# A change to a kernel

A Trainium2 kernel in raw Bass. Each change is traced through the code before it is run; then its result is given, and at the end why.

## The inputs

From the reference program:

~~~python
kernel_name = 'mk_gnn_preln_d4_gnn_r32_b4c809'
~~~

The reference program's inputs, by name, type and shape:

~~~text
x: float32 [3125, 128]
src: int32 [53125]
dst: int32 [53125]
edge_attr_3: float32 [53125, 3]
edge_type_4: int32 [53125]
L0_gnn_Wq: float32 [128, 128]
L0_gnn_Wk: float32 [128, 128]
L0_gnn_Wv: float32 [128, 128]
L0_gnn_Wo: float32 [128, 128]
L0_gnn_bo: float32 [128]
L0_gnn_ln1_g: float32 [128]
L0_gnn_ln1_b: float32 [128]
L0_gnn_W1: float32 [128, 256]
L0_gnn_b1: float32 [256]
L0_gnn_W2: float32 [256, 128]
L0_gnn_b2: float32 [128]
L0_gnn_ln2_g: float32 [128]
L0_gnn_ln2_b: float32 [128]
L1_gnn_W1: float32 [128, 131]
L1_gnn_b1: float32 [128]
L1_gnn_W2: float32 [128, 256]
L1_gnn_b2: float32 [128]
L2_gnn_weights: float32 [4, 128, 128]
L3_gnn_W: float32 [4, 128, 128]
L3_gnn_attn_src: float32 [4, 4, 32]
L3_gnn_attn_dst: float32 [4, 4, 32]
L3_gnn_bias: float32 [128]
L3_gnn_ln_gamma: float32 [128]
L3_gnn_ln_beta: float32 [128]
~~~

## The kernel

This version passes the check below. Parts that the changes do not touch are left out, as marked.

~~~python
import numpy as np
# ... lines 2 to 8 stand in the diff
NB = -(-N // P)
NP = NB * P
NX = NP + P
E = 53125
G = 8
W = 96
M = -(-E // (2 * G * P)) * 2
T = M * G
EP = T * P
Q_MAX = -(-N // W)
H0 = 8
Z0 = H0 + 1
R, H3 = 4, 4
RH = R * H3
GN = 8
GW = 3
NG = NX // GN
GQ_MAX = -(-(-(-N // GN)) // GW)
GX = NG + GW * GQ_MAX + GW
# ... lines 28 to 34 stand in the diff
CHUNK = 512
EPS = 1e-5
def done(step):
    return step + 3
def prev_done(step):
    return step + 2
def free(step):
    return step + 1
def bc(ap, axis, shape):
    return ap.unsqueeze(axis).to_broadcast(shape)
def chunks():
    return [(lo, min(CHUNK, NP - lo)) for lo in range(0, NP, CHUNK)]
def chain(engine, semaphore):
    n = [0]
    def link(instruction):
        n[0] += 1
        instruction.then_inc(semaphore, 1)
        engine.wait_ge(semaphore, n[0])
    return link
class Names:
    pass
class Memory:
    def __init__(self, nc):
        self.nc, self.stack = nc, ExitStack()
        self.stage = f"{nc.next_id()}"
    def __enter__(self):
        return self
    def __exit__(self, *error):
        return self.stack.__exit__(*error)
    def sb(self, name, shape, dtype=F32):
# ... lines 65 to 72 stand in the diff
        return self.stack.enter_context(self.nc.Block())
def prepare(nc, d, r):
    with Memory(nc) as mem:
        macro_dst = mem.sb("macro_dst", [M, G * P], I32)
        tile_dst = mem.sb("tile_dst", [T // 4, 4, P], I32)
        macro_f = mem.sb("macro_f", [M, 2])
        macro_i = mem.sb("macro_i", [M, 2], I32)
        tile_f = mem.sb("tile_f", [T // 4, 4, 2])
        tile_i = mem.sb("tile_i", [T // 4, 4, 2], I32)
        macro_row = mem.sb("macro_row", [P, M, 2], I32)
        tile_row = mem.sb("tile_row", [P, T, 2], I32)
        macro_rf = mem.sb("macro_rf", [P, M, 2])
        tile_rf = mem.sb("tile_rf", [P, T, 2])
        span = mem.sb("span", [P, M])
        gspan = mem.sb("gspan", [P, T])
# ... lines 88 to 90 left out
        base_rows = mem.sb("base_rows", [BASE_ROWS // 2, 2, M], I16)
# ... lines 92 to 104 left out
        loaded, order, extremes, stored, back, iotas, key_done, zero_done, bases_made, base_out = map(
            mem.sem, ("loaded", "order", "extremes", "stored", "back", "iotas", "key_done", "zero_done", "bases_made", "base_out"))
        block = mem.block()
        @block.sync
        def _(sp):
# ... lines 110 to 128 left out
            sp.dma_start(r.base[:, :], d["base_table"].unsqueeze(0)).then_inc(base_out, 16)
# ... lines 130 to 134 left out
        def _(pool):
            for out, step in ((r.iota_w[:, :], 1), (r.iota_g[:, :], 1), (steps[:, :], W), (gsteps[:, :], GW),
                              (r.iota_r[:, :], 1), (iota_p[:, :], 1)):
                pool.iota(out, [[step, out.shape[1]]], base=0, channel_multiplier=0,
                          allow_small_or_imprecise_dtypes=True).then_inc(iotas, 1)
            pool.iota(offset[:, :], [[W, 2]], base=0, channel_multiplier=2 * W,
                      allow_small_or_imprecise_dtypes=True).then_inc(iotas, 1)
            pool.iota(iota_q[:, :], [[0, 1]], base=0, channel_multiplier=1,
                      allow_small_or_imprecise_dtypes=True).then_inc(iotas, 1)
        @block.vector
        def _(dve):
# ... lines 146 to 170 left out
            half = BASE_ROWS // 2
# ... lines 172 to 191 left out
def normalise(nc, r, src, out, relu=False, weight=None, shift=None, residual=None, load=()):
    with Memory(nc) as mem:
# ... lines 194 to 196 left out
        block = mem.block()
        shape = [P, NB, P]
        @block.sync
        def _(sp):
            for to, of in load:
                sp.dma_start(to, of).then_inc(loaded, 16)
            if load:
                sp.wait_ge(loaded, 16 * len(load))
# ... lines 205 to 228 left out
        def _(act):
            act.wait_ge(var_done, 1)
            act.activation(root[:, :], stat[:, :], ACT.Sqrt).then_inc(root_done, 1)
def turn(nc, r, src, out, scale=None, back=False, store=None):
    groups = [(b, min(4, NB - b)) for b in range(0, NB, 4)]
    with Memory(nc) as mem:
        scaled = mem.sb("scaled", [P, NP]) if scale is not None else None
        ps = [mem.ps(f"turned{k}") for k in range(2)]
        scale_done, turned, copied, stored = map(mem.sem, ("scale_done", "turned", "copied", "stored"))
        block = mem.block()
# ... lines 239 to 244 left out
        def _(pe):
            for n, (b, width) in enumerate(groups):
                if scale is not None:
                    pe.wait_ge(scale_done, n + 1)
                if n >= 2:
                    pe.wait_ge(copied, n - 1)
                for j in range(width):
                    last = pe.transpose(ps[n % 2][:, j * P:(j + 1) * P], source[:, (b + j) * P:(b + j + 1) * P], r.ident[:, :])
                last.then_inc(turned, 1)
        @block.scalar
        def _(act):
            for n, (b, width) in enumerate(groups):
                act.wait_ge(turned, n + 1)
                act.activation(out[:, b * P:(b + width) * P], ps[n % 2][:, 0:width * P], ACT.Copy).then_inc(copied, 1)
        @block.vector
        def _(dve):
            if scale is not None:
                for b, width in groups:
                    part = slice(b * P, (b + width) * P)
                    dve.tensor_tensor(scaled[:, part], src[:, part], scale[:, part], ALU.mult).then_inc(scale_done, 1)
        @block.sync
        def _(sp):
            if store is not None:
                for n, (b, width) in enumerate(groups):
                    sp.wait_ge(copied, n + 1)
                    sp.dma_start(store[b * P:(b + width) * P, :].rearrange("(b p) f -> p b f", p=P),
                                 out[:, b * P:(b + width) * P].rearrange("p (b f) -> p b f", f=P)).then_inc(stored, 16)
                sp.wait_ge(stored, 16 * len(groups))
def project(nc, left, right, out, load=(), add=None, stores=()):
    width = right[0].shape[1]
    with Memory(nc) as mem:
        ps = [mem.ps(f"product{k}") for k in range(4)]
        loaded, multiplied, copied, stored = map(mem.sem, ("loaded", "multiplied", "copied", "stored"))
        block = mem.block()
# ... lines 279 to 291 left out
        def _(pe):
            if load:
                pe.wait_ge(loaded, 16 * len(load))
            for b in range(NB):
                if b >= 4:
                    pe.wait_ge(copied, b - 3)
                for n, (lhs, rhs) in enumerate(zip(left, right)):
                    last = pe.matmul(ps[b % 4][:, 0:width], lhs[:, b * P:(b + 1) * P], rhs, start=n == 0, stop=n == len(left) - 1)
                last.then_inc(multiplied, 1)
        @block.vector
        def _(dve):
            if load:
                dve.wait_ge(loaded, 16 * len(load))
            for b in range(NB):
                dve.wait_ge(multiplied, b + 1)
                if add is None:
                    dve.tensor_copy(out[:, b, :], ps[b % 4][:, 0:width]).then_inc(copied, 1)
                else:
                    dve.tensor_tensor(out[:, b, :], ps[b % 4][:, 0:width], add(b), ALU.add).then_inc(copied, 1)
# ... lines 311 to 314 left out
    b.hot = mem.two("hot", [P, G, W])
    b.hot_done, b.seg_done, b.acc_done, b.unit_done, b.part_done = map(mem.sem, ("hot_done", "seg_done", "acc_done", "unit_done", "part_done"))
# ... lines 317 to 322 left out
def make_hot(dve, r, b, m, k, step, used=None):
# ... lines 324 to 331 left out
        last = pe.transpose(b.ps_t[:, j * P:(j + 1) * P], b.hot[k][:, j, :], r.ident[:, :])
# ... lines 333 to 337 left out
def load_window(sp, r, b, table, to, m, k, step, q):
    base = load_base(sp, r, m, q)
# ... lines 340 to 343 left out
def passes_loop(engine, r, credits, stages, each_pass=None, cycles=False, each_cycle=None):
    which = 1 if cycles else 0
# ... lines 346 to 389 left out
def attention_edges(nc, d, r):
    with Memory(nc) as mem:
# ... lines 392 to 399 left out
        msg = mem.two("msg", [P, G, P])
        ps_q = mem.ps("ps_q", [P, G * P])
# ... lines 402 to 404 left out
        rows_in = [mem.sem(f"rows_in{k}") for k in range(2)]
        prod_done, sum_done, clip_done, exp_done, msg_done, ticket, moved, ones_set, cleared = map(
            mem.sem, ("prod_done", "sum_done", "clip_done", "exp_done", "msg_done", "ticket", "moved", "ones_set", "cleared"))
        block = mem.block()
        @block.sync
        def _(sp):
            def load(m, k, pair, step, q):
                sp.wait_ge(prod_done, free(step))
                sp.dma_start(idx[k][:, :], d["src"][:, bass.ds(m * G, G)]).then_inc(idx_in[k], 16)
                load_window(sp, r, b, d["q_table"], [w[:, :] for w in q_win], m, k, step, q)
            passes_loop(sp, r, (), [(0, load)])
        @block.gpsimd
        def _(pool):
            def gather(m, k, pair, step, q):
                pool.wait_ge(idx_in[k], pair * 16 + 16)
                pool.wait_ge(msg_done, free(step))
                gather_rows(pool, kv[k], d["kv_table"], idx[k], rows_in[k], ticket)
            passes_loop(pool, r, (), [(0, gather)])
        @block.vector
        def _(dve):
# ... lines 425 to 430 left out
            def hot(m, k, pair, step, q):
# ... lines 432 to 445 left out
            def accumulate(m, k, pair, step, q):
                base = load_base(dve, r, m, q)
# ... lines 448 to 456 left out
        def _(act):
            act.wait_ge(ones_set, 2)
            def copy(m, k, pair, step, q):
                copy_hot(act, b, k, step)
            def exps(m, k, pair, step, q):
                act.wait_ge(clip_done, done(step))
                act.wait_ge(b.seg_done, free(step))
                act.activation(weight[k][:, :, 0:H0], clipped[k][:, :, :], ACT.Exp, scale=0.25).then_inc(exp_done, 1)
            passes_loop(act, r, (b.copy_done, exp_done), [(0, copy), (1, exps)])
# ... lines 466 to 484 left out
def attention_nodes(nc, d, r, mem0):
    with Memory(nc) as mem:
# ... lines 487 to 491 left out
        made, multiplied, order, inv_done, root_done = map(mem.sem, ("made", "multiplied", "order", "inv_done", "root_done"))
        block = mem.block()
        @block.gpsimd
        def _(pool):
# ... lines 496 to 498 left out
            pool.affine_select(out=head_rows[:, :], in_=head_rows[:, :], compare_op=ALU.is_ge, fill=0.0, base=0,
                               pattern=[[1, P]], channel_multiplier=-(P // H0)).then_inc(made, 1)
            pool.wait_ge(made, 3)
            pool.affine_select(out=head_rows[:, :], in_=head_rows[:, :], compare_op=ALU.is_ge, fill=0.0, base=P // H0 - 1,
                               pattern=[[-1, P]], channel_multiplier=P // H0).then_inc(made, 1)
            pool.affine_select(out=count_rows[:, :], in_=count_rows[:, :], compare_op=ALU.is_ge, fill=0.0, base=-H0,
                               pattern=[[0, P]], channel_multiplier=1).then_inc(made, 1)
        @block.tensor
        def _(pe):
            pe.wait_ge(made, 5)
            for n, (lo, width) in enumerate(chunks()):
                if n >= 2:
                    pe.wait_ge(inv_done, n - 1)
                pe.matmul(ps_h[n % 2][:, 0:width], head_rows[:, :], r.z[0:Z0, lo:lo + width], start=True, stop=True)
                pe.matmul(ps_c[n % 2][:, 0:width], count_rows[:, :], r.z[0:Z0, lo:lo + width], start=True, stop=True).then_inc(multiplied, 1)
        @block.vector
        def _(dve):
            link = chain(dve, order)
            for n, (lo, width) in enumerate(chunks()):
                k, part = n % 2, slice(lo, lo + width)
# ... lines 519 to 525 left out
            dve.sem_inc(root_done, 1)
        @block.scalar
        def _(act):
            act.wait_ge(root_done, 1)
            act.activation(r.root_count[:, :], r.inv_count[:, :], ACT.Sqrt)
def hidden(nc, r, src, weights, bias, out):
    with Memory(nc) as mem:
        ps = [mem.ps(f"ps{k}") for k in range(4)]
        multiplied, copied = map(mem.sem, ("multiplied", "copied"))
        block = mem.block()
        parts = [(half, lo, width) for lo, width in chunks() for half in range(2)]
        @block.tensor
        def _(pe):
            for n, (half, lo, width) in enumerate(parts):
                if n >= 4:
                    pe.wait_ge(copied, n - 3)
                pe.matmul(ps[n % 4][:, 0:width], weights[:, half * P:(half + 1) * P], src[:, lo:lo + width], start=True, stop=True).then_inc(multiplied, 1)
        @block.scalar
        def _(act):
            for n, (half, lo, width) in enumerate(parts):
                act.wait_ge(multiplied, n + 1)
                act.activation(out[half][:, lo:lo + width], ps[n % 4][:, 0:width], ACT.Relu, bias=bias[:, half:half + 1]).then_inc(copied, 1)
def attention_layer(nc, d, r):
# ... lines 549 to 555 left out
    with Memory(nc) as mem:
# ... lines 557 to 559 left out
        rows = mem.sb("rows", [P, 6, P])
        w_1, w_2, bias = mem.sb("w_1", [P, 2 * P]), mem.sb("w_2", [P, 2, P]), mem.sb("bias", [P, 2])
        ready = mem.sem("ready")
# ... lines 563 to 571 left out
        add_rows(nc, x1, rows[:, 3, :])
        project(nc, hid, [w_2[:, 0, :], w_2[:, 1, :]], x1, add=lambda b: x1[:, b, :])
        normalise(nc, r, x1[:, :, :], None, weight=rows[:, 4, :], shift=rows[:, 5, :], residual=r.x[:, :, :])
def add_rows(nc, to, row, load=()):
    with Memory(nc) as mem:
        loaded = mem.sem("loaded")
        added = mem.sem("added")
        block = mem.block()
        @block.sync
        def _(sp):
            for out, of in load:
                sp.dma_start(out, of).then_inc(loaded, 16)
            if load:
                sp.wait_ge(loaded, 16 * len(load))
        @block.vector
        def _(dve):
            if load:
                dve.wait_ge(loaded, 16 * len(load))
            dve.tensor_tensor(to[:, :, :], to[:, :, :], bc(row, 1, [P, NB, P]), ALU.add).then_inc(added, 1)
            dve.wait_ge(added, 1)
def mean_edges(nc, d, r, w_e):
    with Memory(nc) as mem:
        b = edge_buffers(mem, r, False)
        idx = mem.two("idx", [P, G], I32)
        rows = mem.two("rows", [P, G, P])
        attr = mem.two("attr", [3, G * P])
        pre = mem.two("pre", [P, G, P])
        msg = mem.two("msg", [P, G, P])
        ps_e = [mem.ps(f"ps_e{k}", [P, G * P]) for k in range(2)]
        ps_s = [mem.ps(f"ps_s{k}") for k in range(2)]
        idx_in = [mem.sem(f"idx_in{k}") for k in range(2)]
        rows_in = [mem.sem(f"rows_in{k}") for k in range(2)]
        attr_in = [mem.sem(f"attr_in{k}") for k in range(2)]
        edge_done, pre_done, msg_done, ticket, moved, cleared = map(
            mem.sem, ("edge_done", "pre_done", "msg_done", "ticket", "moved", "cleared"))
        block = mem.block()
# ... lines 608 to 614 stand in the diff
        @block.gpsimd
# ... lines 616 to 633 stand in the diff
                pe.wait_ge(b.hot_done, done(step))
                pe.wait_ge(b.acc_done, free(step))
                for j in range(G):
# ... lines 637 to 649 stand in the diff
            dve.wait_ge(cleared, 1)
            start_window(dve, r, moved)
# ... lines 652 to 663 stand in the diff
    dve.wait_ge(b.seg_done, done(step))
    dve.wait_ge(b.acc_done, prev_done(step))
    part = to[0:sums.shape[0], bass.ds(base, W)]
    dve.tensor_tensor(part, part, sums, ALU.add).then_inc(b.acc_done, 1)
def combine(nc, terms, out):
    with Memory(nc) as mem:
        order = mem.sem("order")
        block = mem.block()
        @block.vector
        def _(dve):
            terms(dve, chain(dve, order))
def mean_layer(nc, d, r):
    with Memory(nc) as mem:
        w_x, w_e, w_2 = mem.sb("w_x", [P, P]), mem.sb("w_e", [3, P]), mem.sb("w_2", [P, 2, P])
        rows, out = mem.sb("rows", [P, 2, P]), mem.sb("out", [P, NB, P])
        project(nc, [r.ht], [w_x[:, :]], out,
                load=[(w_x[:, :], d["l1_w1"][0:P, :]), (w_e[:, :], d["l1_w1"][P:P + 3, :]), (w_2[:, :, :], d["l1_w2"]),
                      (rows[:, 0, :], d["l1_b1"].partition_broadcast(P)), (rows[:, 1, :], d["l1_b2"].partition_broadcast(P))],
                add=lambda b: rows[:, 0, :], stores=[(rows_of(d["row_table"]), lambda lo, hi: out[:, lo:hi, :])])
        mean_edges(nc, d, r, w_e)
        mean = mem.sb("mean", [P, NP])
        def divide(dve, link):
            link(dve.tensor_tensor(mean[:, :], r.acc[:, 0:NP], r.inv_count[:, :], ALU.mult))
# ... lines 687 to 691 left out
def sum_edges(nc, d, r):
    with Memory(nc) as mem:
        b = edge_buffers(mem, r, False)
        idx = mem.two("idx", [P, G], I32)
        rows = mem.two("rows", [P, G, P])
        ps_s = [mem.ps(f"ps_s{k}") for k in range(2)]
        idx_in = [mem.sem(f"idx_in{k}") for k in range(2)]
        rows_in = [mem.sem(f"rows_in{k}") for k in range(2)]
        ticket, moved, cleared = map(mem.sem, ("ticket", "moved", "cleared"))
        block = mem.block()
        @block.sync
        def _(sp):
            def load(m, k, pair, step, q):
                sp.wait_ge(b.seg_done, free(step))
                sp.dma_start(idx[k][:, :], d["src"][:, bass.ds(m * G, G)]).then_inc(idx_in[k], 16)
            passes_loop(sp, r, (), [(0, load)])
        @block.gpsimd
        def _(pool):
            def gather(m, k, pair, step, q):
                pool.wait_ge(idx_in[k], pair * 16 + 16)
                pool.wait_ge(b.seg_done, free(step))
                gather_rows(pool, rows[k], d["row_table"], idx[k], rows_in[k], ticket)
            passes_loop(pool, r, (), [(0, gather)])
        @block.tensor
        def _(pe):
            def sums(m, k, pair, step, q):
                pe.wait_ge(b.hot_done, done(step))
                pe.wait_ge(b.acc_done, free(step))
                pe.wait_ge(rows_in[k], (pair * 16 + 16) * G)
                for j in range(G):
                    last = pe.matmul(ps_s[k][:, 0:W], rows[k][:, j, :], b.hot[k][:, j, :], start=j == 0, stop=j == G - 1)
                last.then_inc(b.seg_done, 1)
            passes_loop(pe, r, (b.seg_done,), [(0, sums)])
        @block.vector
        def _(dve):
            dve.memset(r.acc[:, :], 0.0).then_inc(cleared, 1)
            dve.wait_ge(cleared, 1)
            start_window(dve, r, moved)
            def hot(m, k, pair, step, q):
                make_hot(dve, r, b, m, k, step)
            def accumulate(m, k, pair, step, q):
# ... lines 733 to 735 left out
def chebyshev_layer(nc, d, r):
    with Memory(nc) as mem:
# ... lines 738 to 740 left out
        for k in range(1, 4):
            turn(nc, r, t[k - 1], out[:, :, :], scale=r.root_count, store=d["row_table"])
            sum_edges(nc, d, r)
            def recur(dve, link):
                link(dve.tensor_tensor(t[k][:, :], r.acc[:, 0:NP], r.root_count[:, :], ALU.mult))
                if k > 1:
                    link(dve.scalar_tensor_tensor(t[k][:, :], t[k][:, :], 2.0, t[k - 2][:, :], ALU.mult, ALU.subtract))
            combine(nc, recur, None)
        project(nc, t, [w[:, k, :] for k in range(4)], r.x, load=[(w[:, :, :], d["l2_w"])], add=lambda b: r.x[:, b, :])
def relation_select(dve, r, values, picked, m, step, sem_done, sem_sum, tmp):
    hot = r.type_hot[:, bass.ds(m * G, G), :]
    dve.tensor_tensor(tmp[:, :, :, :], values.rearrange("p g (r h) -> p g h r", r=R),
                      hot.unsqueeze(2).to_broadcast([P, G, H3, R]), ALU.mult).then_inc(sem_done, 1)
    dve.wait_ge(sem_done, done(step))
    dve.tensor_reduce(picked[:, :, :], tmp[:, :, :, :], AX.X, ALU.add).then_inc(sem_sum, 1)
    dve.wait_ge(sem_sum, done(step))
def relation_scores(nc, d, r):
    with Memory(nc) as mem:
        b = edge_buffers(mem, r, True)
        idx = mem.two("idx", [P, G], I32)
        rows = mem.two("rows", [P, G, ROW])
# ... lines 762 to 777 stand in the diff
        spill_out = [mem.sem(f"spill_out{k}") for k in range(2)]
        (mul_done, pick_done, add_done, slope_done, gate_done, e_done, tag_done, tag_turn_done, tag_copy_done, max_done,
         best_done, top_done, spill_done, ticket, moved, gmoved, cleared, ones_set, made, top_ready, top_turned, top_copied, stored) = map(
# ... lines 781 to 787 stand in the diff
            sp.wait_ge(ones_set, 2)
            def load(m, k, pair, step, q):
                sp.wait_ge(add_done, free(step))
                sp.dma_start(idx[k][:, :], d["key"][:, bass.ds(m * G, G)]).then_inc(idx_in[k], 16)
                load_window(sp, r, b, d["ed_table"], [w[:, 0:RH] for w in win], m, k, step, q)
            def spill(m, k, pair, step, q):
                sp.wait_ge(rows_in[k], (pair * 16 + 16) * G)
                sp.dma_start(d["spill"][bass.ds(m * P, P), :], rows[k][:, :, :].rearrange("p g f -> p (g f)")).then_inc(spill_out[k], 16)
            def confirm(m, k, pair, step, q):
                sp.wait_ge(spill_out[k], pair * 16 + 16)
                sp.sem_inc(spill_done, 1)
            passes_loop(sp, r, (spill_done,), [(0, load), (2, confirm), (1, spill)], cycles=True)
            sp.wait_ge(top_copied, 4)
            for n in range(4):
                width = min(P, NG - n * P)
                sp.dma_start(d["top_table"][n * P * GN:(n * P + width) * GN, :].rearrange("(g a) c -> g (a c)", a=GN), top_rows[0:width, n, :]).then_inc(stored, 16)
            sp.wait_ge(stored, 64)
        @block.gpsimd
        def _(pool):
            pool.memset(spread[:, :, :], 0.0).then_inc(made, 1)
            pool.wait_ge(made, 1)
# ... lines 809 to 817 stand in the diff
                pool.wait_ge(spill_done, free(step))
                gather_rows(pool, rows[k], d["h_table"], idx[k], rows_in[k], ticket)
            passes_loop(pool, r, (), [(0, gather)], cycles=True)
        @block.scalar
# ... lines 822 to 829 stand in the diff
            for n in range(4):
                width = min(P, NG - n * P)
# ... lines 832 to 844 stand in the diff
            def look_up(m, k, pair, step, q):
                pe.wait_ge(b.copy_done, done(step))
                pe.wait_ge(b.win_in[k], pair * 16 + 16)
                pe.wait_ge(gate_done, prev_done(step))
                for j in range(G):
                    last = pe.matmul(look[:, j, :], b.hot_t[k][:, j * P:(j + 1) * P], win[k][:, :], start=True, stop=True)
                last.then_inc(b.look_done, 1)
            def spread_tags(m, k, pair, step, q):
                pe.wait_ge(tag_copy_done, done(step))
                first = pe.snap(step * (2 * GW))
# ... lines 855 to 861 stand in the diff
            passes_loop(pe, r, (b.turn_done, b.look_done, tag_turn_done, max_done), [(0, turn), (2, spread_tags), (0, look_up), (1, turn_tags)], cycles=True)
# ... lines 863 to 877 stand in the diff
            start_window(dve, r, moved)
            def hot(m, k, pair, step, q):
                dve.wait_ge(b.turn_done, free(step))
                rel = r.rel[:, bass.ds(m, 1), :].rearrange("p o g -> p (o g)")
                dve.tensor_tensor(b.hot[k][:, :, :], bc(r.window[:, :], 1, [P, G, W]), bc(rel, 2, [P, G, W]),
                                  ALU.is_equal).then_inc(b.hot_done, 1)
                dve.wait_ge(tag_turn_done, free(step))
                rel = r.group_rel[:, bass.ds(m * G, G)]
                dve.tensor_tensor(tagged[k][:, :, 0:GW * GN], bc(gwin[:, :], 1, [P, G, GW * GN]),
                                  bc(rel, 2, [P, G, GW * GN]), ALU.not_equal)
            def scores(m, k, pair, step, q):
                dve.wait_ge(b.look_done, done(step))
                relation_select(dve, r, look[:, :, 0:RH], picked, m, step, mul_done, pick_done, tmp)
                dve.wait_ge(rows_in[k], (pair * 16 + 16) * G)
                dve.tensor_tensor(total[:, :, :], rows[k][:, :, P:ROW], picked[:, :, :], ALU.add).then_inc(add_done, 1)
                dve.wait_ge(add_done, done(step))
                dve.scalar_tensor_tensor(slope[:, :, :], total[:, :, :], 0.2, total[:, :, :], ALU.mult, ALU.max).then_inc(slope_done, 1)
                dve.wait_ge(slope_done, done(step))
                dve.tensor_tensor(gated[:, :, :], slope[:, :, :], look[:, :, RH:RH + 1].to_broadcast([P, G, H3]), ALU.mult).then_inc(gate_done, 1)
                dve.wait_ge(gate_done, done(step))
                dve.wait_ge(e_done, prev_done(step))
# ... lines 899 to 907 stand in the diff
                    dve.wait_ge(b.unit_done, first + (g + 1))
                    dve.tensor_reduce(best[:, g, half * 4:half * 4 + 4], ps_m[g][:, :].rearrange("p (g e) -> p g e", g=4), AX.X, ALU.max).then_inc(best_done, 1)
            def first_maxima(m, k, pair, step, q):
                dve.wait_ge(top_done, prev_done(step))
                maxima(step, 0)
            def last_maxima(m, k, pair, step, q):
                _, groups = nc.values_load_multi_w_load_instructions(r.tile_group[0:1, bass.ds(m * G, G)], engines=[mybir.EngineType.DVE],
                                                                     min_val=0, max_val=NG - 1)
                maxima(step, 1)
# ... lines 917 to 927 stand in the diff
                        [(0, hot), (2, first_maxima), (1, scores), (2, last_maxima)],
                        each_pass=lambda n, q: (move_window(dve, r, moved, n),
                                                dve.tensor_scalar(gwin[:, :], gwin[:, :], float(GW * GN), None, ALU.add).then_inc(gmoved, 1),
# ... lines 931 to 937 stand in the diff
        rows = mem.two("rows", [P, G, ROW])
        msg = mem.two("msg", [P, G, P])
        typed = mem.two("typed", [P, G, R * W])
        win = mem.two("win", [W, RH + 1])
        tmp = mem.sb("tmp", [P, G, H3, R])
        picked, less = (mem.sb(n, [P, G, H3]) for n in ("picked", "less"))
        gated, power = mem.two("gated", [P, G, H3]), mem.two("power", [P, G, H3])
        placed = mem.two("placed", [P, G, R, H3])
        typed_window = mem.sb("typed_window", [P, R * W])
        ps_q = mem.ps("ps_q")
        look = ps_q[:, 0:G * (RH + 1)].rearrange("p (g c) -> p g c", g=G)
        ps_s = [mem.ps(f"ps_s{k}") for k in range(2)]
        ps_z = [mem.ps(f"ps_z{k}") for k in range(2)]
        rows_in = [mem.sem(f"rows_in{k}") for k in range(2)]
        (mul_done, pick_done, less_done, gate_done, exp_done, typed_done, place_done, msg_done, z_done, moved, tmoved, cleared, ones_set) = map(
            mem.sem, ("mul_done", "pick_done", "less_done", "gate_done", "exp_done", "typed_done", "place_done", "msg_done", "z_done",
                      "moved", "tmoved", "cleared", "ones_set"))
        block = mem.block()
        @block.sync
        def _(sp):
            sp.wait_ge(ones_set, 2)
            def load(m, k, pair, step, q):
                sp.wait_ge(msg_done, free(step))
                sp.dma_start(rows[k][:, :, :].rearrange("p g f -> p (g f)"), d["spill"][bass.ds(m * P, P), :]).then_inc(rows_in[k], 16)
                load_window(sp, r, b, d["top_table"], [w[:, 0:RH] for w in win], m, k, step, q)
            passes_loop(sp, r, (), [(0, load)])
        @block.scalar
        def _(act):
            def exps(m, k, pair, step, q):
                act.wait_ge(gate_done, done(step))
                act.wait_ge(msg_done, free(step))
                act.activation(power[k][:, :, :], gated[k][:, :, :], ACT.Exp).then_inc(exp_done, 1)
            passes_loop(act, r, (b.copy_done, exp_done), [(1, exps), (0, lambda m, k, pair, step, q: copy_hot(act, b, k, step))])
        @block.tensor
        def _(pe):
            def turn_and_look(m, k, pair, step, q):
                turn_hot(pe, r, b, k, step)
                pe.wait_ge(b.copy_done, done(step))
                pe.wait_ge(b.win_in[k], pair * 16 + 16)
                pe.wait_ge(gate_done, prev_done(step))
# ... lines 978 to 980 left out
            def sums(m, k, pair, step, q):
                pe.wait_ge(place_done, done(step))
                pe.wait_ge(b.acc_done, free(step))
# ... lines 984 to 986 left out
                pe.wait_ge(msg_done, done(step))
                pe.wait_ge(typed_done, done(step))
# ... lines 989 to 993 left out
        def _(dve):
            for k in range(2):
                dve.memset(win[k][:, RH:RH + 1], 1.0).then_inc(ones_set, 1)
            dve.memset(r.z[:, :], 0.0).then_inc(cleared, 1)
            dve.memset(r.acc4[:, :, :], 0.0).then_inc(cleared, 1)
            dve.wait_ge(cleared, 2)
            start_window(dve, r, moved)
            for n in range(R):
                dve.tensor_scalar(typed_window[:, n * W:(n + 1) * W], r.iota_w[:, :], float(n * KIND), None, ALU.add).then_inc(tmoved, 1)
            dve.wait_ge(tmoved, R)
            def hot(m, k, pair, step, q):
# ... lines 1005 to 1025 left out
            def accumulate(m, k, pair, step, q):
                base = load_base(dve, r, m, q)
# ... lines 1028 to 1038 left out
def relation_nodes(nc, d, r, out, rows, load):
    with Memory(nc) as mem:
# ... lines 1041 to 1047 left out
        loaded, made, turned, order, inv_ready, back, copied, spread_done, scaled, summed, stored, hb_done = map(
            mem.sem, ("loaded", "made", "turned", "order", "inv_ready", "back", "copied", "spread_done", "scaled", "summed", "stored", "hb_done"))
        block = mem.block()
# ... lines 1051 to 1053 left out
        def _(sp):
            for to, of in load:
                sp.dma_start(to, of).then_inc(loaded, 16)
            sp.wait_ge(loaded, 16 * len(load))
        @block.gpsimd
        def _(pool):
            pool.memset(head_rows[:, :, :], 0.0).then_inc(made, 1)
            pool.wait_ge(made, 1)
            view = head_rows[:, :, :].rearrange("c n (h f) -> c n h f", h=H3)
            pool.affine_select(out=view, in_=view, compare_op=ALU.not_equal, fill=1.0, base=0,
                               pattern=[[H3, R], [1, H3], [0, P // H3]], channel_multiplier=-1).then_inc(made, 1)
            pool.wait_ge(loaded, 16 * len(load))
            pool.tensor_tensor(hb[:, :, :], r.h[:, :, :], bc(rows[:, 0, :], 1, [P, NB, P]), ALU.add).then_inc(hb_done, 1)
        @block.tensor
        def _(pe):
# ... lines 1069 to 1080 left out
            def spread(u):
# ... lines 1082 to 1101 left out
        def _(act):
            for n, (b, width) in enumerate(blocks4):
                act.wait_ge(back, n + 1)
                act.activation(inv_t[:, b * P:(b + width) * P], ps_t[0:RH, 0:width * P], ACT.Copy).then_inc(copied, 1)
# ... lines 1106 to 1125 left out
def relation_layer(nc, d, r):
# ... lines 1127 to 1135 left out
            def _(sp):
                for to, of in load:
                    sp.dma_start(to, of).then_inc(loaded, 16)
            @block.vector
            def _(dve):
                link = chain(dve, order)
                dve.wait_ge(loaded, 48)
                for n in range(2):
                    link(dve.tensor_tensor(tmp[:, :], w[:, :], attn[:, n, :], ALU.mult))
                    link(dve.tensor_reduce(w_a[:, n * RH:(n + 1) * RH], tmp[:, :].rearrange("p (c k) -> p c k", k=P // H3), AX.X, ALU.add))
# ... lines 1146 to 1153 left out
    with Memory(nc) as mem:
        rows, out = mem.sb("rows", [P, 3, P]), mem.sb("out", [P, NB, P])
# ... lines 1156 to 1158 left out
def relation_tables(nc, d, r, w, w_a, out, ea):
    with Memory(nc) as mem:
        ps = [mem.ps(f"ps{k}") for k in range(3)]
        ps_a = [mem.ps(f"ps_a{k}") for k in range(3)]
        multiplied, copied, copied_a, stored = map(mem.sem, ("multiplied", "copied", "copied_a", "stored"))
        block = mem.block()
        @block.tensor
        def _(pe):
            for b in range(NB):
                if b >= 3:
                    pe.wait_ge(copied, b - 2)
                    pe.wait_ge(copied_a, b - 2)
                lhs = r.ht[:, b * P:(b + 1) * P]
                pe.matmul(ps[b % 3][:, :], lhs, w[:, :], start=True, stop=True)
                pe.matmul(ps_a[b % 3][:, 0:2 * RH], lhs, w_a[:, :], start=True, stop=True).then_inc(multiplied, 1)
        @block.scalar
        def _(act):
            for b in range(NB):
                act.wait_ge(multiplied, b + 1)
                act.activation(out[:, b, :, 0:P], ps[b % 3][:, :].rearrange("p (r f) -> p r f", r=R), ACT.Copy).then_inc(copied, 1)
        @block.vector
        def _(dve):
            for b in range(NB):
                dve.wait_ge(multiplied, b + 1)
                dve.tensor_copy(ea[:, b, :], ps_a[b % 3][:, RH:2 * RH])
                dve.tensor_copy(out[:, b, :, P:ROW], ps_a[b % 3][:, 0:RH].rearrange("p (r h) -> p r h", r=R)).then_inc(copied_a, 1)
# ... lines 1185 to 1214 left out
        r.ident = mem.sb("ident", [P, P])
        r.typed_rel = mem.sb("typed_rel", [P, T])
        r.passes = mem.sb("passes", [P, 3], I32)
        r.base = mem.sb("base", [1, BASE_ROWS * M], I16)
        r.tile_group = mem.sb("tile_group", [1, T], I32)
        before = nc.snapshot_sems()
# ... lines 1221 to 1229 left out
        block = mem.block()
        @block.sync
        def _(sp):
            sp.dma_start(d["out"], r.x[:, :, :]).then_inc(stored, 16)
            sp.wait_ge(stored, 16)
# ... lines 1235 to 1267 left out
    for name, shape, dtype in (("macro_bounds", [2 * M], I32), ("tile_bounds", [2 * T], I32), ("key", [P, T], I32),
                               ("kv_table", [NP, 2 * P], F32), ("q_table", [NX, P], F32), ("row_table", [NP, P], F32),
                               ("h_table", [R * NP, ROW], F32), ("spill", [M * P, G * ROW], F32), ("base_table", [BASE_ROWS * M], I16), ("ed_table", [NX, RH], F32),
                               ("top_table", [NX, RH], F32)):
# ... lines 1272 to 1276 left out
~~~

## The check

Each version is built for the chip and then run in the instruction-level simulator with its race detector on. The run must end, and the outputs must be finite and agree with the reference within bounds. A version can fail by a data race, a semaphore race, a deadlock, NaN or inf, wrong values, a read of memory that it has not written, or a refusal by the build. The simulator fills memory that was never written with NaN and refuses most reads of bytes that still belong to an earlier tile. The race detector takes semaphore waits and drains, with what follows from them, as order. Queue order serves between TensorE's matmuls and transposes, except in the row-tile case below; on another engine it does not order a compute instruction's write after an earlier compute instruction's read, whatever the distance. It also counts as data races, when nothing orders them, two engines on one PSUM bank and 32-partition quadrant, reads included; two matmuls from different row tiles of one tiling mode into one bank and quadrant; and two Pool instructions in which different Q7 cores both read or both write the same 16 partitions, the cores being counted from each operand's start partition. A wait on an engine's compute instruction covers its earlier compute instructions. Most reads of SBUF or PSUM bytes last written under another tensor's name are refused, padding included.

## Change 1, to the kernel above

~~~diff
--- before.py
+++ after.py
@@ -2,7 +2,7 @@
 from contextlib import ExitStack
 import concourse.bass as bass
 from concourse import mybir
-F32, I32, I16 = mybir.dt.float32, mybir.dt.int32, mybir.dt.int16
+F32, BF16, I32, I16 = mybir.dt.float32, mybir.dt.bfloat16, mybir.dt.int32, mybir.dt.int16
 ALU, ACT, AX = mybir.AluOpType, mybir.ActivationFunctionType, mybir.AxisListType
 P = 128
 N = 3125
@@ -28,7 +28,8 @@
 PASS_MAX = GQ_MAX
 BASE_ROWS = PASS_MAX + PASS_MAX % 2
 ROW = P + H3
-TAG = GW * GN + RH
+PARTS = 3
+TAG = GW * GN + PARTS * RH
 BIG = 1e30
 KIND = 1 << 13
 FAR = 1 << 20
@@ -65,8 +66,8 @@
         return self.stack.enter_context(self.nc.sbuf_tensor(f"{name}_{self.stage}", shape, dtype))
     def two(self, name, shape, dtype=F32):
         return [self.sb(f"{name}{k}", shape, dtype) for k in range(2)]
-    def ps(self, name, shape=(P, CHUNK)):
-        return self.stack.enter_context(self.nc.psum_tensor(f"{name}_{self.stage}", list(shape), F32))
+    def ps(self, name, shape=(P, CHUNK), dtype=F32):
+        return self.stack.enter_context(self.nc.psum_tensor(f"{name}_{self.stage}", list(shape), dtype))
     def sem(self, name):
         return self.nc.alloc_semaphore(f"{name}_{self.stage}")
     def block(self):
@@ -608,7 +609,7 @@
         @block.sync
         def _(sp):
             def load(m, k, pair, step, q):
-                sp.wait_ge(edge_done, free(step))
+                sp.wait_ge(pre_done, free(step))
                 sp.dma_start(idx[k][:, :], d["src"][:, bass.ds(m * G, G)]).then_inc(idx_in[k], 16)
                 sp.dma_start(attr[k][:, :], d["edge_attr"][:, bass.ds(m * (G * P), G * P)]).then_inc(attr_in[k], 16)
             passes_loop(sp, r, (), [(0, load)])
@@ -616,18 +617,16 @@
         def _(pool):
             def gather(m, k, pair, step, q):
                 pool.wait_ge(idx_in[k], pair * 16 + 16)
-                pool.wait_ge(edge_done, free(step))
+                pool.wait_ge(pre_done, free(step))
                 gather_rows(pool, rows[k], d["row_table"], idx[k], rows_in[k], ticket)
             passes_loop(pool, r, (), [(0, gather)])
         @block.tensor
         def _(pe):
             def edges(m, k, pair, step, q):
-                pe.wait_ge(rows_in[k], (pair * 16 + 16) * G)
                 pe.wait_ge(attr_in[k], pair * 16 + 16)
                 pe.wait_ge(pre_done, free(step))
                 for j in range(G):
-                    pe.matmul(ps_e[k][:, j * P:(j + 1) * P], attr[k][:, j * P:(j + 1) * P], w_e[:, :], start=True, stop=False)
-                    last = pe.matmul(ps_e[k][:, j * P:(j + 1) * P], r.ident[:, :], rows[k][:, j, :], start=False, stop=True)
+                    last = pe.matmul(ps_e[k][:, j * P:(j + 1) * P], attr[k][:, j * P:(j + 1) * P], w_e[:, :], start=True, stop=True)
                 last.then_inc(edge_done, 1)
             def sums(m, k, pair, step, q):
                 pe.wait_ge(msg_done, done(step))
@@ -637,13 +636,6 @@
                     last = pe.matmul(ps_s[k][:, 0:W], msg[k][:, j, :], b.hot[k][:, j, :], start=j == 0, stop=j == G - 1)
                 last.then_inc(b.seg_done, 1)
             passes_loop(pe, r, (edge_done, b.seg_done), [(0, edges), (1, sums)])
-        @block.scalar
-        def _(act):
-            def copy(m, k, pair, step, q):
-                act.wait_ge(edge_done, done(step))
-                act.wait_ge(msg_done, free(step))
-                act.activation(pre[k][:, :, :].rearrange("p g f -> p (g f)"), ps_e[k][:, :], ACT.Copy).then_inc(pre_done, 1)
-            passes_loop(act, r, (pre_done,), [(0, copy)])
         @block.vector
         def _(dve):
             dve.memset(r.acc[:, :], 0.0).then_inc(cleared, 1)
@@ -652,12 +644,15 @@
             def hot(m, k, pair, step, q):
                 make_hot(dve, r, b, m, k, step)
             def leaky(m, k, pair, step, q):
+                dve.wait_ge(edge_done, done(step))
+                dve.wait_ge(rows_in[k], (pair * 16 + 16) * G)
+                dve.tensor_tensor(pre[k][:, :, :], rows[k][:, :, :], ps_e[k][:, :].rearrange("p (g f) -> p g f", g=G), ALU.add).then_inc(pre_done, 1)
                 dve.wait_ge(pre_done, done(step))
                 dve.wait_ge(b.seg_done, free(step))
                 dve.scalar_tensor_tensor(msg[k][:, :, :], pre[k][:, :, :], 0.01, pre[k][:, :, :], ALU.mult, ALU.max).then_inc(msg_done, 1)
             def accumulate(m, k, pair, step, q):
                 add_window(dve, r, b, ps_s[k][:, 0:W], r.acc, m, step, q)
-            passes_loop(dve, r, (b.hot_done, msg_done, b.acc_done), [(0, hot), (1, leaky), (2, accumulate)],
+            passes_loop(dve, r, (b.hot_done, pre_done, msg_done, b.acc_done), [(0, hot), (1, leaky), (2, accumulate)],
                         lambda n, q: move_window(dve, r, moved, n))
 def add_window(dve, r, b, sums, to, m, step, q):
     base = load_base(dve, r, m, q)
@@ -762,16 +757,18 @@
         win = mem.two("win", [W, RH + 1])
         tmp = mem.sb("tmp", [P, G, H3, R])
         picked, total, slope, gated = (mem.sb(n, [P, G, H3]) for n in ("picked", "total", "slope", "gated"))
-        tagged = mem.two("tagged", [P, G, TAG])
-        tagged_t = mem.sb("tagged_t", [TAG, G * P])
-        spread = mem.sb("spread", [TAG, GW, P])
+        placed, rest = mem.sb("placed", [P, G, RH]), mem.two("rest", [P, G, RH])
+        tagged = mem.two("tagged", [P, G, TAG], BF16)
+        tagged_t = mem.two("tagged_t", [TAG, G * P], BF16)
+        spread = mem.sb("spread", [TAG, GW, P], BF16)
+        ident16 = mem.sb("ident16", [P, P], BF16)
         gwin = mem.sb("gwin", [P, GW * GN])
         best = mem.sb("best", [P, GW, G])
-        top = mem.sb("top", [P, GX])
+        top = mem.two("top", [P, GX])
         top_rows = mem.sb("top_rows", [P, 4, P])
         ps_q = mem.ps("ps_q")
         look = ps_q[:, 0:G * (RH + 1)].rearrange("p (g c) -> p g c", g=G)
-        ps_b = mem.ps("ps_b", [TAG, G * P])
+        ps_b = [mem.ps(f"ps_b{k}", [TAG, G * P], BF16) for k in range(2)]
         ps_m = [mem.ps(f"ps_m{n}") for n in range(GW)]
         idx_in = [mem.sem(f"idx_in{k}") for k in range(2)]
         rows_in = [mem.sem(f"rows_in{k}") for k in range(2)]
@@ -781,7 +778,7 @@
             mem.sem, ("mul_done", "pick_done", "add_done", "slope_done", "gate_done", "e_done", "tag_done", "tag_turn_done",
                       "tag_copy_done", "max_done", "best_done", "top_done", "spill_done", "ticket", "moved", "gmoved", "cleared",
                       "ones_set", "made", "top_ready", "top_turned", "top_copied", "stored"))
-        reset_done, pe_ticket = mem.sem("reset_done"), mem.sem("pe_ticket")
+        reset_done, pe_ticket, split_done = map(mem.sem, ("reset_done", "pe_ticket", "split_done"))
         block = mem.block()
         @block.sync
         def _(sp):
@@ -809,9 +806,10 @@
             view = spread[:, :, :].rearrange("t g (a c) -> t g a c", c=RH)
             pool.affine_select(out=view, in_=view, compare_op=ALU.not_equal, fill=-BIG, base=0,
                                pattern=[[GN, GW], [1, GN], [0, RH]], channel_multiplier=-1).then_inc(made, 1)
-            pool.wait_ge(made, 2)
-            pool.affine_select(out=view, in_=view, compare_op=ALU.not_equal, fill=1.0, base=GW * GN,
-                               pattern=[[0, GW], [0, GN], [1, RH]], channel_multiplier=-1).then_inc(made, 1)
+            for n in range(PARTS):
+                pool.wait_ge(made, n + 2)
+                pool.affine_select(out=view, in_=view, compare_op=ALU.not_equal, fill=1.0, base=GW * GN + n * RH,
+                                   pattern=[[0, GW], [0, GN], [1, RH]], channel_multiplier=-1).then_inc(made, 1)
             def gather(m, k, pair, step, q):
                 pool.wait_ge(idx_in[k], pair * 16 + 16)
                 pool.wait_ge(add_done, free(step))
@@ -822,8 +820,8 @@
         def _(act):
             def copy_tags(m, k, pair, step, q):
                 act.wait_ge(tag_turn_done, done(step))
-                act.wait_ge(max_done, prev_done(step))
-                act.activation(tagged_t[:, :], ps_b[:, :], ACT.Copy).then_inc(tag_copy_done, 1)
+                act.wait_ge(max_done, free(step))
+                act.activation(tagged_t[k][:, :], ps_b[k][:, :], ACT.Copy).then_inc(tag_copy_done, 1)
             passes_loop(act, r, (b.copy_done, tag_copy_done),
                         [(0, lambda m, k, pair, step, q: copy_hot(act, b, k, step)), (1, copy_tags)], cycles=True)
             act.wait_ge(top_turned, 1)
@@ -832,13 +830,14 @@
                 act.activation(top_rows[0:width, n, :], ps_q[0:width, n * P:(n + 1) * P], ACT.Copy).then_inc(top_copied, 1)
         @block.tensor
         def _(pe):
-            pe.wait_ge(made, 3)
+            pe.wait_ge(made, PARTS + 2)
+            pe.wait_ge(cleared, 4)
             def turn_tags(m, k, pair, step, q):
                 pe.wait_ge(tag_done, done(step))
-                pe.wait_ge(tag_copy_done, prev_done(step))
+                pe.wait_ge(tag_copy_done, free(step))
                 pe.sem_inc(pe_ticket, 1)
                 for j in range(G):
-                    last = pe.transpose(ps_b[:, j * P:(j + 1) * P], tagged[k][:, j, :], r.ident[:, :])
+                    last = pe.transpose(ps_b[k][:, j * P:(j + 1) * P], tagged[k][:, j, :], ident16[:, :])
                 last.then_inc(tag_turn_done, 1)
             def turn(m, k, pair, step, q):
                 turn_hot(pe, r, b, k, step)
@@ -855,7 +854,7 @@
                 for half in range(2):
                     for g in range(GW):
                         pe.wait_ge(best_done, first + (half * GW + g + 1))
-                        last = pe.matmul(ps_m[g][:, :], spread[:, g, :], tagged_t[:, half * CHUNK:(half + 1) * CHUNK], start=True, stop=True)
+                        last = pe.matmul(ps_m[g][:, :], spread[:, g, :], tagged_t[k][:, half * CHUNK:(half + 1) * CHUNK], start=True, stop=True)
                         last.then_inc(b.unit_done, 1)
                 pe.wait_ge(b.unit_done, first + 2 * GW)
                 pe.sem_inc(max_done, 1)
@@ -863,15 +862,17 @@
             pe.wait_ge(top_ready, 1)
             for n in range(4):
                 width = min(P, NG - n * P)
-                last = pe.transpose(ps_q[0:width, n * P:(n + 1) * P], top[:, n * P:n * P + width], r.ident[:, :])
+                last = pe.transpose(ps_q[0:width, n * P:(n + 1) * P], top[0][:, n * P:n * P + width], r.ident[:, :])
             last.then_inc(top_turned, 1)
         @block.vector
         def _(dve):
             for k in range(2):
                 dve.memset(win[k][:, RH:RH + 1], 1.0).then_inc(ones_set, 1)
             dve.memset(r.e[:, :, :], 0.0).then_inc(cleared, 1)
-            dve.memset(top[:, :], 0.0).then_inc(cleared, 1)
-            dve.wait_ge(cleared, 2)
+            for k in range(2):
+                dve.memset(top[k][:, :], 0.0).then_inc(cleared, 1)
+            dve.tensor_copy(ident16[:, :], r.ident[:, :]).then_inc(cleared, 1)
+            dve.wait_ge(cleared, 4)
             dve.sem_inc(best_done, GW)
             dve.tensor_copy(gwin[:, :], r.iota_g[:, :]).then_inc(gmoved, 1)
             dve.wait_ge(gmoved, 1)
@@ -899,9 +900,21 @@
                 e = r.e[:, bass.ds(m * G, G), :]
                 dve.tensor_tensor(e, e, gated[:, :, :], ALU.add).then_inc(e_done, 1)
                 dve.wait_ge(e_done, done(step))
-                dve.tensor_tensor(tagged[k][:, :, GW * GN:TAG].rearrange("p g (r h) -> p g r h", r=R),
+                dve.tensor_tensor(placed[:, :, :].rearrange("p g (r h) -> p g r h", r=R),
                                   bc(r.type_hot[:, bass.ds(m * G, G), :], 3, [P, G, R, H3]),
-                                  bc(e, 2, [P, G, R, H3]), ALU.mult).then_inc(tag_done, 1)
+                                  bc(e, 2, [P, G, R, H3]), ALU.mult).then_inc(split_done, 1)
+                left = placed
+                for n in range(PARTS):
+                    dve.wait_ge(split_done, step * (2 * PARTS - 1) + (2 * n + 1))
+                    part = tagged[k][:, :, GW * GN + n * RH:GW * GN + (n + 1) * RH]
+                    copied = dve.tensor_copy(part, left[:, :, :])
+                    if n == PARTS - 1:
+                        copied.then_inc(tag_done, 1)
+                        break
+                    copied.then_inc(split_done, 1)
+                    dve.wait_ge(split_done, step * (2 * PARTS - 1) + (2 * n + 2))
+                    dve.tensor_tensor(rest[n][:, :, :], left[:, :, :], part, ALU.subtract).then_inc(split_done, 1)
+                    left = rest[n]
             def maxima(step, half):
                 first = dve.snap(step * (2 * GW) + half * GW)
                 for g in range(GW):
@@ -917,11 +930,10 @@
                 dve.wait_ge(best_done, dve.snap(step * (2 * GW)) + 3 * GW)
                 shift = dve.snap(q * GW)
                 for j in range(G):
-                    part = top[:, bass.ds(groups[j] + shift, GW)]
-                    last = dve.tensor_tensor(part, part, best[:, :, j], ALU.max)
-                    last.then_inc(b.part_done, 1)
-                    if j < G - 1:
-                        dve.wait_ge(b.part_done, step * G + j + 1)
+                    if j >= 2:
+                        dve.wait_ge(b.part_done, step * G + (j - 1))
+                    part = top[j % 2][:, bass.ds(groups[j] + shift, GW)]
+                    dve.tensor_tensor(part, part, best[:, :, j], ALU.max).then_inc(b.part_done, 1)
                 dve.wait_ge(b.part_done, step * G + G)
                 dve.sem_inc(top_done, 1)
             passes_loop(dve, r, (b.hot_done, mul_done, pick_done, add_done, slope_done, gate_done, e_done, tag_done, top_done),
@@ -931,7 +943,7 @@
                                                 dve.wait_ge(gmoved, n + 2)), cycles=True,
                         each_cycle=lambda c: (dve.tensor_copy(gwin[:, :], r.iota_g[:, :]).then_inc(reset_done, 1),
                                               dve.wait_ge(reset_done, c + 1)))
-            dve.sem_inc(top_ready, 1)
+            dve.tensor_tensor(top[0][:, :], top[0][:, :], top[1][:, :], ALU.max).then_inc(top_ready, 1)
 def relation_edges(nc, d, r):
     with Memory(nc) as mem:
         b = edge_buffers(mem, r, True)
~~~

### Trace

1. The hunks, in order.
 - `BF16` is added. `PARTS = 3` makes `TAG` = 24 + 48 = 72 (it was 40). `ps` takes a dtype.
 - `mean_edges`: SP and Pool wait on `pre_done` instead of `edge_done`. PE loses the identity matmul and its `rows_in` wait. The ACT block goes. `leaky` on DVE adds `rows` to `ps_e`, and DVE credits `pre_done`.
 - `relation_scores` buffers: `placed` and `rest` are new, with `ident16`. `tagged`, `tagged_t` and `spread` become bf16, `tagged_t`, `top` and `ps_b` become pairs, and `split_done` is new.
 - Pool's `spread` gets three diagonals. ACT and PE tag waits change from `prev_done` to `free`. PE waits `made` 5 and `cleared` 4.
 - DVE clears two tops, splits the score into three parts, alternates `top[j % 2]`, and merges at the end.

2. `mean_edges`, credits. `done(step)` is step+3, so each semaphore in the scheme starts from a credit of 2. The removed ACT block credited `pre_done` through `passes_loop(act, r, (pre_done,), ...)`. The new DVE call lists `(b.hot_done, pre_done, msg_done, b.acc_done)`, so the credit still exists once. Without it PE's `pre_done` wait at step 0 (value 1) would never open.

3. Who frees `idx[k]`, `attr[k]` and `rows[k]`? At step 2, SP waits for `pre_done` >= 3, the add of step 0. That add runs after DVE's `edge_done` >= 3 (PE has read `attr[0]`) and `rows_in[0]` >= 128 (the gather has landed, so it has read `idx[0]`). Overwriting both is ordered. Pool's overwrite of `rows[0]` follows the add itself, its only reader now. PE's overwrite of `ps_e[0]` waits on the same value, and its reader is the add.

4. Is `pre[k]` safe on DVE, where queue order does not order a write after a read? The add of step 2 writes `pre[0]`, read by the step 0 `scalar_tensor_tensor`. Between them DVE waits `pre_done` >= done(1), and that increment comes from an instruction later than the step 0 read. The wait covers it. `pre` to `msg` in one step has its own wait, and `msg[k]` keeps `seg_done` free.

5. Operands of the add: `rows` in SBUF, `ps_e` in PSUM, output in SBUF. The PSUM page of the Trainium skill allows a VectorE instruction one PSUM tensor input, so this is legal. `ps_e[k]` is 4 KiB, two banks, and PE fills the other `ps_e` meanwhile. Matmuls now have `start=True, stop=True` on disjoint columns, with no accumulation left to disturb.

6. Does the schedule still move? In iteration i, PE runs edges(i) then sums(i-1), and DVE runs hot(i), leaky(i-1), accumulate(i-2). edges(i) needs leaky(i-2), which DVE ran one iteration earlier. leaky(i-1) needs edges(i-1) and the sums of i-3. sums(i-1) needs leaky(i-1), which needs nothing from later PE work. There is no cycle.

7. `spread` on Pool. The memset gives `made` 1 and the first select 2. The loop waits 2, 3, 4 and leaves 3, 4, 5. PE waits 5. The diagonals hit partition 24 + 16n + c, ending at 71 = TAG - 1. All operands start at partition 0. The values 1.0 and about -1e30 fit bf16's exponent range.

8. PSUM. `ps_b` was [40, 1024] fp32, two banks. It is now two tensors of 1024 * 2 = 2048 bytes, one bank each. The bank count is unchanged. Transposes write their input dtype: input, identity and output are all bf16. The skill's PSUM warning on 2-byte transposes is about odd counts and stepped outputs. Here each run is 128 elements at byte offsets j*256, so pairs are aligned. ACT may read bf16 from PSUM.

9. `cleared`: `r.e` 1, two tops 3, `ident16` 4. DVE and PE both wait 4, so `ident16` is written before the first transpose. DVE's setup before that waits on nothing from PE.

10. Tag pipeline. turn_tags(2) writes `ps_b[0]` after `tag_copy_done` >= 3, the step 0 copy. copy_tags(2) writes `tagged_t[0]` after `max_done` >= 3, which PE raises only after waiting `unit_done` for all six matmuls of step 0. `spread_tags` reads `tagged_t[k]` behind `tag_copy_done` done. `tagged[0]` at step 2 is rewritten behind `tag_turn_done` free in `hot`, which precedes `scores` of that step.

11. `split_done`, by hand at step 0. `placed` gives 1; n=0 waits 1, copy gives 2, waits 2, subtract gives 3; n=1 waits 3, copy 4, waits 4, subtract 5; n=2 waits 5 and copies with `tag_done`. Five increments per step match `step * (2 * PARTS - 1)`; at step 10 the first wait is 51 after 50 earlier ones. It is absent from the credits, and the waits assume zero, as `part_done` does.

12. Write-after-read across steps. `placed` is last read by the n=0 subtract, waited at 3. `rest[0]` is last read by the n=1 subtract, waited at 5. `rest[1]` is read by the final copy, whose `tag_done` DVE does not wait for. The next step's `relation_select` waits `mul_done` from a later DVE instruction, which covers it before `rest[1]` is rewritten. `rest` has indices 0 and 1 only, because n=2 breaks.

13. Values. Three bf16 parts of 8 significant bits hold an fp32 score: each subtraction removes the leading bits exactly. The parts multiply 1.0 and add in fp32, so unmasked entries return the score. Masked entries are about -1e30 and lose every max against the zero start. No infinity arises.

14. `top`. At j=2 the wait is step*8 + 1, the j=0 update, the previous writer of `top[0]`; at j=7 it is step*8 + 6, the j=5 update. j=0 and 1 follow the previous step's wait for all 8. Both tops start at zero, and the closing max joins them after the last step's wait of 8 and before `top_ready`. PE reads `top[0]` behind `top_ready`. The slice width is 812, as before.

15. Space. `top` grows 3248 bytes, `placed` and `rest` 1536, `ident16` 256, while `tagged` and `spread` shrink by 256 and 768. That is about 4 KiB more. The full total cannot be formed. The pass's `relation_edges`, with `typed` at 24 KiB, `msg` at 8 KiB and the same edge buffers and rows, visibly asks more than `relation_scores`, so this block is unlikely to set the peak.

16. Weighing. No fault was met. The riskiest new access is the reuse of the split buffers on DVE, closed by `dve.wait_ge(split_done, step * (2 * PARTS - 1) + (2 * n + 1))` together with the later waits of the next step. What remains is a builder rule on bf16 operands or the unseen allocations. The forecast is that the version should pass.

Verdict before the run: it passes the check (chance of passing: 85 in 100).

### Result

The version passed the check.

## Why change 1 passed

A near version failed with a data race:

~~~text
RaceCondition: Single-core race (core 0)
WRITE(pre_2276) without proper synchronization with prior op READ(pre_2276) which is DVE instruction #786, but this WRITE is only synchronized with DVE instructions through #785.
[cut]
~~~

From that version to this one:

~~~diff
--- before.py
+++ after.py
@@ -597,5 +597,5 @@
         rows = mem.two("rows", [P, G, P])
         attr = mem.two("attr", [3, G * P])
-        pre = mem.sb("pre", [P, G, P])
+        pre = mem.two("pre", [P, G, P])
         msg = mem.two("msg", [P, G, P])
         ps_e = [mem.ps(f"ps_e{k}", [P, G * P]) for k in range(2)]
@@ -647,8 +647,8 @@
                 dve.wait_ge(edge_done, done(step))
                 dve.wait_ge(rows_in[k], (pair * 16 + 16) * G)
-                dve.tensor_tensor(pre[:, :, :], rows[k][:, :, :], ps_e[k][:, :].rearrange("p (g f) -> p g f", g=G), ALU.add).then_inc(pre_done, 1)
+                dve.tensor_tensor(pre[k][:, :, :], rows[k][:, :, :], ps_e[k][:, :].rearrange("p (g f) -> p g f", g=G), ALU.add).then_inc(pre_done, 1)
                 dve.wait_ge(pre_done, done(step))
                 dve.wait_ge(b.seg_done, free(step))
-                dve.scalar_tensor_tensor(msg[k][:, :, :], pre[:, :, :], 0.01, pre[:, :, :], ALU.mult, ALU.max).then_inc(msg_done, 1)
+                dve.scalar_tensor_tensor(msg[k][:, :, :], pre[k][:, :, :], 0.01, pre[k][:, :, :], ALU.mult, ALU.max).then_inc(msg_done, 1)
             def accumulate(m, k, pair, step, q):
                 add_window(dve, r, b, ps_s[k][:, 0:W], r.acc, m, step, q)
~~~

The write of `pre` moved from the copy in the removed ACT block to the add in `leaky` on DVE, so DVE now both writes and reads `pre`. The check says that outside TensorE queue order does not order a write after an earlier read. The two slots of `pre = mem.two("pre", [P, G, P])` put a whole step, with its wait, between a read and the next write of a slot. The step 2 add writes `pre[0]`, last read by the step 0 `scalar_tensor_tensor`. Between them step 1 executes `dve.wait_ge(pre_done, done(step))` with value 4, an increment from the step 1 add, which DVE issues after that read. A wait on an engine's compute instruction covers its earlier compute instructions.

With the single `pre` of the near version, each step's add overwrites what the `scalar_tensor_tensor` of the step before reads. Where it raced, the latest DVE increment waited on is likely that of the add of the step before, one instruction before that read; which step raced cannot be told, since the bodies of `make_hot` and `passes_loop` are left out. The message fits: the write is synchronized "only" through #785, the read is #786. The likely pair is the add as #785 and the `scalar_tensor_tensor` as #786; the message names no opcodes. The `edge_done` wait does not help: PE's list `[(0, edges), (1, sums)]` puts a step's `edges` ahead of the `sums` that waits on the previous step's `msg_done`, and the `pre_done` that `edges` waits on is that of two steps back.

The deciding rule comes from the check and is confirmed by the message. The near version's effect on a chip was not run.

The trace in hindsight. Step 4 decided it: it named the `pre` reuse and closed it with the `pre_done` wait of the step between, the protection whose loss the near version shows. One wording is false: step 14 calls 812 the slice width, but 812 is the width of `top`, and the slice is `GW` = 3 wide. Recounted: `split_done` rises by 5 a step, `made` reaches 5, `cleared` 4, `top` is 812 wide, and the growth in step 15 is 4016 bytes. Steps 2, 6 and 11 lean on the body of `passes_loop`, which is left out, for the credit of two and the stage order; step 15 could form no total. The pass settles the doubts of step 16 about the build accepting bf16 operands and about space.

To carry over. When a producer moves onto the engine that already consumes its buffer, check that between each read and the next write of the same slot that engine has an explicit drain or a wait that covers the read, such as one on an increment from its own compute instruction issued at or after the read. With two slots, the wait inside the intervening step can serve.
